# A change to a kernel

A Trainium2 kernel in raw Bass. Each change is traced through the code before it is run; then its result is given, and at the end why.

## The inputs

From the reference program:

~~~python
kernel_name = 'mk_adaln_d4_jaxref_r8_b0ee57'
~~~

The reference program's inputs, by name, type and shape:

~~~text
L0_attn_x: float32 [2, 1024, 128]
L0_attn_in_proj_w: float32 [4, 384, 128]
L0_attn_in_proj_b: float32 [4, 384]
L0_attn_out_proj_w: float32 [4, 128, 128]
L0_attn_out_proj_b: float32 [4, 128]
L0_attn_ffn1_w: float32 [4, 512, 128]
L0_attn_ffn1_b: float32 [4, 512]
L0_attn_ffn2_w: float32 [4, 128, 512]
L0_attn_ffn2_b: float32 [4, 128]
L0_attn_ln1_w: float32 [4, 128]
L0_attn_ln1_b: float32 [4, 128]
L0_attn_ln2_w: float32 [4, 128]
L0_attn_ln2_b: float32 [4, 128]
L0_attn_final_w: float32 [128]
L0_attn_final_b: float32 [128]
L0_ffn_gate_w: float32 [16, 128]
L0_ffn_expert_w: float32 [16, 128, 128]
L0_ffn_expert_b: float32 [16, 128]
L0_c: float32 [2, 128]
L0_wmod: float32 [128, 768]
L1_attn_Wq: float32 [128, 128]
L1_attn_bq: float32 [128]
L1_attn_Wk: float32 [128, 128]
L1_attn_bk: float32 [128]
L1_attn_Wv: float32 [128, 128]
L1_attn_bv: float32 [128]
L1_attn_Wo: float32 [128, 128]
L1_attn_bo: float32 [128]
L1_attn_nrope_freq: float32 [1]
L1_ffn_router_w: float32 [8, 128]
L1_ffn_router_bias: float32 [8]
L1_ffn_sw1: float32 [128, 256]
L1_ffn_sw3: float32 [128, 256]
L1_ffn_sw2: float32 [256, 128]
L1_ffn_ew1: float32 [8, 128, 128]
L1_ffn_ew2: float32 [8, 128, 128]
L1_c: float32 [2, 128]
L1_wmod: float32 [128, 768]
L2_attn_diff: float32 [4, 128, 128]
L2_attn_h_in_proj_w: float32 [512, 128]
L2_attn_h_conv_w: float32 [256, 4]
L2_attn_h_conv_b: float32 [256]
L2_attn_h_x_proj_w: float32 [40, 256]
L2_attn_h_dt_proj_w: float32 [256, 8]
L2_attn_h_dt_proj_b: float32 [256]
L2_attn_h_A_log: float32 [256, 16]
L2_attn_h_D_param: float32 [256]
L2_attn_h_out_proj_w: float32 [128, 256]
L2_attn_d_in_proj_w: float32 [512, 128]
L2_attn_d_conv_w: float32 [256, 4]
L2_attn_d_conv_b: float32 [256]
L2_attn_d_x_proj_w: float32 [40, 256]
L2_attn_d_dt_proj_w: float32 [256, 8]
L2_attn_d_dt_proj_b: float32 [256]
L2_attn_d_A_log: float32 [256, 16]
L2_attn_d_D_param: float32 [256]
L2_attn_d_out_proj_w: float32 [128, 256]
L2_ffn_gate_w: float32 [8, 128]
L2_ffn_gate_b: float32 [8]
L2_ffn_w1: float32 [8, 128, 128]
L2_ffn_b1: float32 [8, 128]
L2_ffn_w2: float32 [8, 128, 128]
L2_ffn_b2: float32 [8, 128]
L2_ffn_w3: float32 [8, 128, 128]
L2_ffn_b3: float32 [8, 128]
L2_c: float32 [2, 128]
L2_wmod: float32 [128, 768]
L3_attn_Wq: float32 [128, 128]
L3_attn_bq: float32 [128]
L3_attn_Wk: float32 [128, 128]
L3_attn_bk: float32 [128]
L3_attn_Wv: float32 [128, 128]
L3_attn_bv: float32 [128]
L3_attn_Wo: float32 [128, 128]
L3_attn_bo: float32 [128]
L3_ffn_router_w1: float32 [128, 128]
L3_ffn_router_w2: float32 [128, 16]
L3_ffn_w1: float32 [16, 128, 256]
L3_ffn_w2: float32 [16, 128, 256]
L3_ffn_w3: float32 [16, 256, 128]
L3_c: float32 [2, 128]
L3_wmod: float32 [128, 768]
~~~

## The kernel

This version passes the check below. Parts that the changes do not touch are left out, as marked.

~~~python
from contextlib import ExitStack, contextmanager
import numpy as np
import concourse.bass as bass
from concourse import mybir
F32 = mybir.dt.float32
BF16 = mybir.dt.bfloat16
U32 = mybir.dt.uint32
ALU = mybir.AluOpType
ACT = mybir.ActivationFunctionType
AX_X = mybir.AxisListType.X
P = 128
B, T = 2, 1024
N = B * T
CH = 512
NCH = N // CH
NBLK = N // P
HEADS, DH = 16, 8
# ... lines 18 to 24 left out
GROUP = 4
NGRP = HEADS // GROUP
# ... lines 27 to 47 left out
def phase(nc, *names):
    with ExitStack() as ctx:
        sems = [ctx.enter_context(nc.semaphore(n)) for n in names]
        with nc.Block(no_gpsimd_drain=True) as block:
            yield (block, *sems)
        numbers = sorted(s.num for s in sems)
        cuts = [i for i in range(1, len(numbers)) if numbers[i] != numbers[i - 1] + 1]
        for a, b in zip([0, *cuts], [*cuts, len(numbers)]):
            nc.all_engine_barrier(sems_to_clear=range(numbers[a], numbers[b - 1] + 1))
def chunk(t, c):
    return t[:, c * CH:(c + 1) * CH]
# ... lines 59 to 63 left out
    def sb(name, shape, dt=F32):
        return ctx.enter_context(sbuf(nc, name, shape, dt))
    M.x = sb("x_T", [P, N])
    M.h = sb("h_T", [P, N])
    M.mean = sb("mean_weights", [P, P])
    M.ident = sb("ident", [P, P])
    M.ones = sb("ones_weights", [P, P])
    M.identb = sb("ident_bf16", [P, P], BF16)
    M.mask_kq = sb("mask_kq", [P, P], BF16)
    M.mask_row = sb("mask_row", [P, T])
    M.eps = sb("eps", [P, 1])
    M.mod = sb("mod", [P, 4, 6, B])
    M.ps = ctx.enter_context(nc.psum_tensor("ps", [P, 8, CH], F32))
# ... lines 77 to 87 left out
        pos = tmp.enter_context(sbuf(nc, "positions", [P, T], F32))
        ang = tmp.enter_context(sbuf(nc, "angle", [P, T], F32))
        half = tmp.enter_context(sbuf(nc, "half_angle", [P, T], F32))
# ... lines 91 to 167 left out
                step(dve.tensor_copy(c(8), rcol("turn")))
# ... lines 169 to 200 left out
class Plan:
# ... lines 202 to 206 left out
        self.NT = len(self.tasks)
        self.kbs = [4 * half + 4 for _, _, half, _ in self.tasks]
        self.slot, self.use = [], []
        seen = [0, 0]
        for _, _, half, _ in self.tasks:
# ... lines 212 to 217 left out
        half = self.tasks[tau][2]
# ... lines 219 to 224 left out
        self.task_first, self.task_end, at = [], [], 0
# ... lines 226 to 235 left out
        half = self.tasks[tau][2]
# ... lines 237 to 252 left out
    def lay_steps(self):
        NQ = 4 * self.layers + 4
        items = [self.side_items(q) for q in range(NQ)]
        at, ready = [0] * NQ, [0.0 if q < 4 else None for q in range(NQ)]
# ... lines 257 to 304 left out
        def add(task=None, t=None, units=(), first=(0, 0), cost=0.0):
# ... lines 306 to 329 left out
        turned = 0
# ... lines 331 to 343 left out
        done = 0.0
# ... lines 345 to 370 left out
        for s, step in enumerate(self.steps):
# ... lines 372 to 409 left out
        self.splits, total, self.split_at = [], 0, {}
# ... lines 411 to 457 left out
    def __init__(self, layers, ffn, rotate, slots, bias_rows, col, weights_at, affine, gain=None, tables=None, loads=()):
        self.layers, self.ffn, self.rotate, self.col = layers, ffn, rotate, col
        self.slots, self.bias_rows = slots, bias_rows
        self.weights_at, self.affine, self.gain, self.tables, self.loads = weights_at, affine, gain, tables, loads
def decoder(nc, M, D, F, W=None):
    SLOTS = F.slots
    plan = Plan(F.layers, F.ffn, F.rotate, SLOTS)
    col = F.col
    steps, tasks = plan.steps, plan.tasks
    S2_BANK, RING, O_BANK, SIDE = 3, 3, 6, 7
    ROWS = 4 * GROUP
    with ExitStack() as tmp:
        def sb(name, shape, dt=F32):
            return tmp.enter_context(sbuf(nc, name, shape, dt))
# ... lines 472 to 480 left out
        turned = sb("max_rows", [3 * ROWS, 2, P], BF16)
# ... lines 482 to 489 left out
        hid = sb("ffn_hidden", [P, 4, CH]) if F.ffn else None
        turn_a = sb("turn_plain", [P, CH]) if F.rotate else None
        turn_b = sb("turn_swapped", [P, CH]) if F.rotate else None
        update = sb("o_update", [P, 2, CH]) if F.gain else None
# ... lines 494 to 632 left out
                def turn(v, tau):
                    pe.wait_ge(max_split, plan.splits[tau])
                    if v >= RING:
                        pe.wait_ge(unit_done, v - RING + 1)
                    pe.matmul(M.ps[0:3 * ROWS, S2_BANK + v % RING, 0:P], m3[:, tau % 2].rearrange("p c r -> p (c r)"),
                              M.identb[:], start=True, stop=True).then_inc(s2_ready, 1)
# ... lines 639 to 840 left out
                def turn(v, tau):
                    act.wait_ge(s2_ready, v + 1)
                    if tau >= 2:
                        half = tasks[tau - 2][2]
                        act.wait_ge(rows_in[half][plan.slot[tau - 2]], 48 * (plan.use[tau - 2] + 1))
                    act.activation(turned[:, tau % 2, :], M.ps[0:3 * ROWS, S2_BANK + v % RING, 0:P],
                                   ACT.Copy).then_inc(unit_done, 1)
# ... lines 848 to 971 left out
def transformer(nc, M, D):
    with ExitStack() as ctx:
        W = ctx.enter_context(sbuf(nc, "l0_weights", [P, 2, L0_WIDTH], F32))
# ... lines 975 to 1017 left out
    def done(ins):
        ins.then_inc(sem, 1)
        count[0] += 1
        eng.wait_ge(sem, count[0])
    return done
class Norm:
    SIGNALS = ("mean_ready", "centred", "squared", "var_ready", "var_saved", "power_set", "rstd_ready", "rstd_spread",
               "scaled", "normed")
    PER = CH // P
    def __init__(self, nc, M, ctx, src, dst, scale, shift, mean_banks=(0, 1), spread_banks=(6, 7, 0, 1)):
        self.M, self.src, self.dst, self.scale_of, self.shift_of = M, src, dst, scale, shift
# ... lines 1029 to 1083 left out
        act.activation(chunk(self.dst, c), chunk(self.sqr, c), ACT.Identity, bias=self.shift_of(c // 2),
                       scale=self.scale_of(c // 2)).then_inc(self.normed, 1)
class Router:
    SIGNALS = ("ids_made", "logits_ready", "shifted", "exped", "chain", "parted", "turned", "gates_in")
    TURN_BANKS = (0, 1, 6, 7)
    def __init__(self, nc, M, D, ctx, E, kind, router, bias=None, full=False, bank=6):
        def sb(name, shape, dt=F32):
            return ctx.enter_context(sbuf(nc, name, shape, dt))
        self.bank = bank
        self.M, self.E, self.kind, self.router, self.bias = M, E, kind, router, bias
        self.lg = sb("logits", [P, NBLK, E])
        self.pr = sb("scores", [P, NBLK, E])
        self.sel = sb("selected", [P, NBLK, E])
        self.one = [sb("first_hot", [P, NBLK, E]), sb("second_hot", [P, NBLK, E])]
        self.stat = sb("row_stat", [P, NBLK])
        self.ok = sb("row_ok", [P, NBLK])
        self.top = sb("top8", [P, NBLK, 8])
        self.idx = sb("top8_at", [P, NBLK, 8], U32)
        self.idxf = sb("top8_at_f", [P, NBLK, 8])
# ... lines 1103 to 1108 left out
        self.rows = sb("spread_rows", [96, 16, P], BF16)
# ... lines 1110 to 1133 left out
        E, lg, pr, sel, one, stat, ok, top = (self.E, self.lg, self.pr, self.sel, self.one, self.stat, self.ok, self.top)
        w, w3 = self.w, self.w3
        done = steps(dve, self.chain)
# ... lines 1137 to 1185 left out
    def turn(self, pe, c):
        if c == 0:
            pe.wait_ge(self.parted, 1)
        for k in range(4):
            blk, at = 4 * c + k, slice(k * P, (k + 1) * P)
            if self.full is not None:
                pe.matmul(self.M.ps[96:96 + self.E, self.TURN_BANKS[c], at], self.w[:, blk, :], self.M.ident[:],
                          start=True, stop=True)
            mm = pe.matmul(self.M.ps[0:96, self.TURN_BANKS[c], at], self.w3[:, blk, :], self.M.identb[:], start=True,
                           stop=True)
        mm.then_inc(self.turned, 1)
# ... lines 1197 to 1203 left out
def moe_l0(nc, M, D):
    E, K, R, AHEAD, SINGLE = 16, 8, 24, 20, 10
# ... lines 1206 to 1208 left out
        def sb(name, shape, dt=F32):
            return ctx.enter_context(sbuf(nc, name, shape, dt))
# ... lines 1211 to 1399 left out
def moe_l1(nc, M, D):
    E, S = 8, 2
    with ExitStack() as ctx:
        def sb(name, shape, dt=F32):
            return ctx.enter_context(sbuf(nc, name, shape, dt))
        up = sb("experts_up", [P, E, P])
        down = sb("experts_down", [P, E, P])
# ... lines 1407 to 1411 left out
        silu = sb("shared_silu", [P, 2, CH])
        hid = sb("expert_hidden", [P, NCH * E, CH])
# ... lines 1414 to 1549 left out
def moe_l2(nc, M, D):
    E, TURN_AT = 8, 12
    with ExitStack() as ctx:
        def sb(name, shape, dt=F32):
            return ctx.enter_context(sbuf(nc, name, shape, dt))
        w = sb("experts", [P, 3, E, P])
        bias = sb("expert_bias", [P, 2, E])
# ... lines 1557 to 1560 left out
        R = 3
# ... lines 1562 to 1566 left out
        with phase(nc, *Norm.SIGNALS, *Router.SIGNALS, "small_in", "weights_in", "up1", "relu1", "up2", "relu2",
                   "spread_ready", "weighed_ready", "down_ready", "added") as (block, *sems):
            norm.attach(sems[:n])
            G.attach(sems[n:n + r])
            small_in, weights_in, up1, relu1, up2, relu2, spread_ready, weighed_ready, down_ready, added = sems[n + r:]
# ... lines 1572 to 1695 left out
def attn_l3(nc, M, D):
    with ExitStack() as ctx:
        W = ctx.enter_context(sbuf(nc, "l3_weights", [P, L3_WIDTH]))
        xpos = ctx.enter_context(sbuf(nc, "xpos", [P, 4, T]))
        def col(l, name):
# ... lines 1701 to 1706 left out
        loads = [(W[:], D["l3_weights"]), (xpos[:].rearrange("p k t -> p (k t)"), D["xpos"])]
# ... lines 1708 to 1718 left out
def attn_l1(nc, M, D):
# ... lines 1720 to 1723 left out
    with ExitStack() as ctx:
        def sb(name, shape, dt=F32):
            return ctx.enter_context(sbuf(nc, name, shape, dt))
        W = sb("l1_weights", [P, L1_WIDTH])
        def col(name):
# ... lines 1729 to 1735 left out
        ones = sb("ones", [P, P], BF16)
        units = [(what, c) for c in range(NCH) for what in range(2)]
        with ExitStack() as tmp:
            plain = tmp.enter_context(sbuf(nc, "plain", [P, 2, CH]))
            turned = tmp.enter_context(sbuf(nc, "turned", [P, 2, CH]))
# ... lines 1741 to 1815 left out
        with ExitStack() as tmp:
# ... lines 1817 to 1841 left out
            with phase(nc, *[f"rows_in{s}" for s in range(NS1)], "s1_ready", "s1_done", "joined", "side_ready", "side_free",
# ... lines 1843 to 1850 left out
                def _(pe):
# ... lines 1852 to 1867 left out
                    def turn(s):
                        side_free_for("turn", s)
                        pe.wait_ge(joined, s + 1)
                        pe.transpose(M.ps[0:H1 * 4, SIDE, 0:P], rowmax[:, s % 2, :], M.ident[:]).then_inc(side_ready, 1)
                    def second(u):
# ... lines 1873 to 1881 left out
                        bank = S2_BANK + 2 * (u % 2)
# ... lines 1883 to 1899 left out
                    def total(s):
# ... lines 1901 to 1933 left out
                def _(act):
# ... lines 1935 to 1939 left out
                    for u in range(NS1 * QB):
# ... lines 1941 to 1945 left out
                        bank = S2_BANK + 2 * (u % 2)
                        act.activation(prob[:, u % PROBS, :, :], M.ps[:, bank:bank + 2, :], ACT.Exp,
                                       scale=DH1 ** -0.5).then_inc(exp_done, 1)
# ... lines 1949 to 2053 left out
DI, NS, TAPS, RANK = 2, 16, 4, 8
# ... lines 2055 to 2059 left out
def mamba(nc, M, D):
    PAD = TAPS - 1
    IN_BANKS = (2, 4, 6, 0)
    with ExitStack() as ctx:
        def sb(name, shape, dt=F32):
            return ctx.enter_context(sbuf(nc, name, shape, dt))
        W = sb("l2_weights", [P, L2_WIDTH])
        def col(name, k=0, w=None):
# ... lines 2068 to 2091 left out
        with ExitStack() as tmp:
# ... lines 2093 to 2098 left out
            with phase(nc, *Norm.SIGNALS, "weights_in", "padded", "in_ready", "copied0", "copied1", "gated", "tap", "silu_done", "dbl_ready",
# ... lines 2100 to 2168 left out
                def _(act):
# ... lines 2170 to 2174 left out
                    def gates(b):
                        for d in range(DI):
                            for c in range(2):
                                act.wait_ge(in_ready, 8 * b + 4 + 2 * d + c + 1)
                                act.activation(chunk(gate[:, d, :], 2 * b + c), M.ps[:, IN_BANKS[DI + d] + c, :],
                                               ACT.Silu).then_inc(gated, 1)
                    def silu(d, b):
                        act.wait_ge(tap, TAPS * (DI * b + d + 1))
                        act.activation(part(u, d, b), part(conv, d, b), ACT.Silu,
                                       bias=col("conv_b", d, 1)).then_inc(silu_done, 1)
                    def dbl_copy(b):
                        for c in range(2):
                            act.wait_ge(dbl_ready, 2 * b + c + 1)
                            act.activation(chunk(dbl, 2 * b + c), M.ps[0:96, 4 + 2 * b + c, :],
                                           ACT.Copy).then_inc(dbl_copied, 1)
                    def biases(d, b, pre):
                        act.wait_ge(step_ready, 4 * b + 2 * d + 2)
                        act.activation(pre[:, d, :], M.ps[:, 2 * d:2 * d + 2, :].rearrange("p a t -> p (a t)"),
                                       ACT.Identity, bias=col("dt_b", d, 1)).then_inc(biased, 1)
# ... lines 2194 to 2209 left out
                    for d in range(DI):
                        act.wait_ge(abs_done, d + 1)
                        act.activation(ex[:, d, :], ex[:, d, :], ACT.Exp, scale=-1.0).then_inc(exp_done, 1)
                    act.activation(negA[:], col("a_log"), ACT.Exp).then_inc(a_ready, 1)
                    act.wait_ge(padded, 1)
                    for d in range(DI):
                        act.wait_ge(exp_done, d + 1)
                        act.activation(part(slope, d, 0), ex[:, d, :], ACT.Identity, bias=minus[:],
                                       scale=0.5).then_inc(slope_ready, 1)
# ... lines 2219 to 2225 left out
                def _(dve):
# ... lines 2227 to 2232 left out
                    def convolve(d, b):
# ... lines 2234 to 2236 left out
                        for k in range(TAPS):
                            at = L2_COLS["conv_w"][0] + d * TAPS + k
# ... lines 2239 to 2267 left out
        with ExitStack() as tmp:
            def tb(name, shape, dt=F32):
                return tmp.enter_context(sbuf(nc, name, shape, dt))
            R, BR = 3, 3
# ... lines 2272 to 2279 left out
            with phase(nc, *[f"b_in{s}" for s in range(BR)], *[f"c_in{s}" for s in range(BR)], "decay_ready", "inflow_ready", "scanned", "read",
                       "summed", "y_ready", "weighted0", "weighted1", "out_ready", "added", "abs_done", "exp_done",
                       "plus", "slope_ready", "log_done", "chain", "delta_ready", "du_ready") as (block, *sems):
                b_in, c_in = sems[:BR], sems[BR:2 * BR]
                (decay_ready, inflow_ready, scanned, read, summed, y_ready, weighted0, weighted1, out_ready,
                 added, abs_done, exp_done, plus, slope_ready, log_done, chain, delta_ready, du_ready) = sems[2 * BR:]
# ... lines 2286 to 2297 left out
                def _(pe):
                    def gather(i):
# ... lines 2300 to 2307 left out
                        mm.then_inc(summed, 1)
# ... lines 2309 to 2321 left out
                def _(act):
                    for i in range(LAST):
# ... lines 2324 to 2329 left out
                        act.activation(M.ps[:, 2 * (i % 2):2 * (i % 2) + 2, :].rearrange("p a t -> p (a t)"),
                                       part(delta, d, b), ACT.Exp,
                                       scale=negA[:, d * NS + n:d * NS + n + 1]).then_inc(decay_ready, 1)
                        if i in (1, 2):
                            act.activation(ex[:, i - 1, :], pre1[:, i - 1, :], ACT.Abs).then_inc(abs_done, 1)
                        elif i in (3, 4):
                            act.wait_ge(abs_done, i - 2)
                            act.activation(ex[:, i - 3, :], ex[:, i - 3, :], ACT.Exp, scale=-1.0).then_inc(exp_done, 1)
                        elif i in (5, 6):
                            act.wait_ge(exp_done, i - 4)
                            act.activation(part(slope, i - 5, 1), ex[:, i - 5, :], ACT.Identity, bias=minus[:],
                                           scale=0.5).then_inc(slope_ready, 1)
# ... lines 2342 to 2369 left out
                def _(dve):
# ... lines 2371 to 2379 left out
                    def read_out(i):
# ... lines 2381 to 2384 left out
                        if i >= R:
                            dve.wait_ge(summed, i - R + 1)
                        dve.tensor_tensor(hc[:, i % R, :], st[:, i % R, :], csb[:, g % BR, :], ALU.mult).then_inc(read, 1)
                    def total(b):
                        for d in range(DI):
                            dve.wait_ge(summed, DI * (NS * (b + 1) - 1) + d + 1)
# ... lines 2391 to 2393 left out
                    for i in range(LAST + 1):
# ... lines 2395 to 2406 left out
                        elif i == HALF + 2:
                            total(0)
                    total(1)
# ... lines 2410 to 2412 left out
                    for c in range(NCH):
                        dve.wait_ge(out_ready, c + 1)
                        dve.scalar_tensor_tensor(chunk(M.x, c), M.ps[:, c, :], M.mod[:, 2, 2, c // 2:c // 2 + 1],
                                                 chunk(M.x, c), ALU.mult, ALU.add)
class ExpertsL3:
    E, F = 16, 2
    def __init__(self, nc, ctx, D):
        self.up = ctx.enter_context(sbuf(nc, "l3_gate_and_value", [P, 2, self.E, self.F, P]))
        self.down = ctx.enter_context(sbuf(nc, "l3_down", [P, self.E, self.F, P]))
        self.loads = [(self.up[:].rearrange("p k e f d -> p (k e f d)"), D["l3_up"]),
                      (self.down[:].rearrange("p e f d -> p (e f d)"), D["l3_down"])]
def moe_l3(nc, M, D, out):
    E, F, CAP = 16, 2, 32
    ROWS = 64
    SEL = E * CAP
# ... lines 2428 to 2477 stand in the diff
                for dst, src in X.loads:
                    sp.dma_start(dst, src).then_inc(experts_in, 16)
                for c in range(NCH):
                    sp.wait_ge(x_ready, c + 1)
                    sp.dma_start(chunk(out, c), chunk(M.x, c)).then_inc(stored, 16)
                sp.wait_ge(stored, 16 * NCH)
            @block.gpsimd
            def _(pool):
                norm.set_power(pool)
                pool.iota(tokid[:], pattern=[[P, QB]], base=0, channel_multiplier=1,
                          allow_small_or_imprecise_dtypes=True).then_inc(made, 1)
                pool.iota(pos[:], pattern=[[1, T]], base=0, channel_multiplier=0,
                          allow_small_or_imprecise_dtypes=True).then_inc(made, 1)
                pool.memset(ones[:], 1.0).then_inc(made, 1)
# ... lines 2492 to 2494 left out
            def _(pe):
                for c in range(NCH):
                    norm.mean(pe, c)
                for c in range(NCH):
                    norm.variance(pe, c)
                for c in range(NCH):
                    norm.spread_back(pe, c)
                pe.wait_ge(router_in, 16)
                for c in range(NCH):
# ... lines 2504 to 2582 stand in the diff
                    norm.square(act, c)
                for c in range(NCH):
                    norm.finish(act, c)
# ... lines 2586 to 2620 stand in the diff
                    norm.save_var(dve, c)
# ... lines 2622 to 2641 stand in the diff
                            diag[:, k, b, :].rearrange("p (e s) -> p e s", s=CAP),
                            vals[:].unsqueeze(1).to_broadcast([ROWS, E, CAP]),
# ... lines 2644 to 2654 stand in the diff
                    if blk == 0:
                        dve.wait_ge(spread_ready, b + 1)
                    if k >= 4:
# ... lines 2658 to 2688 stand in the diff
    _used.clear()
    with ExitStack() as ctx:
        M = Memory()
        for name in ("q_rows", "k_rows"):
            D = {**D, name: nc.dram_tensor(name, (2, 3, DH, NGRP, B, 2, GROUP, CH), BF16, kind="Internal").ap()}
        D = {**D, "sum_rows": nc.dram_tensor("sum_rows", (2, HEADS, CH), F32, kind="Internal").ap()}
        D = {**D, "o_rows": nc.dram_tensor("o_rows", (2, NGRP, P, CH), F32, kind="Internal").ap()}
# ... lines 2696 to 2702 left out
def constants():
    import math
    bf = np.dtype("bfloat16")
    pos = np.arange(T)
    k_aux = np.zeros((9, T), np.float32)
    k_aux[0:3] = (pos // P) * P
    k_aux[3:6] = pos % P
    k_aux[6:9] = -1.0
    base = 2.0 ** (-2.0 ** (-(math.log2(HEADS) - 3)))
    slopes = (base ** np.arange(1, HEADS + 1)).astype(np.float32)
# ... lines 2713 to 2717 left out
    for i, part in enumerate((hi, mid, lo)):
# ... lines 2719 to 2736 left out
    rows = np.repeat(np.arange(DH), NGRP * GROUP)
# ... lines 2738 to 2741 left out
def layout(i):
# ... lines 2743 to 2774 left out
    col = lambda n: i["L3_attn_" + n][:, None]
    wq, wk, wv = (i["L3_attn_" + n].T for n in ("Wq", "Wv", "Wk"))
    a["l3_weights"] = np.concatenate([
        wq[:, perm], wq[:, swap], wk[:, perm], wk[:, swap], wv, np.broadcast_to(i["L3_attn_bk"], (P, P)),
        i["L3_attn_Wo"].T, col("bq")[perm], col("bq")[swap], col("bv")[perm], col("bv")[swap], col("bo")], 1)
# ... lines 2780 to 2783 left out
    bits = [((j >> k) & 1).astype(np.float32)[:, None] for k in range(4)]
    turn = np.where(spatial, 2 * np.pi / (T - 1), 0.0).astype(np.float32)[:, None]
    sign = np.where(spatial, np.where(dim < 48, 1.0, -1.0), 0.0).astype(np.float32)[:, None]
    g = {n: i["L1_attn_" + n] for n in ("Wq", "Wk", "Wv", "Wo", "bq", "bk", "bv", "bo")}
    a["l1_weights"] = np.concatenate([
        g["Wq"], g["Wq"][:, swap1], g["Wk"], g["Wk"][:, swap1], g["Wv"], np.broadcast_to(g["bv"], (P, P)), g["Wo"],
        g["bq"][:, None], g["bq"][swap1, None], g["bk"][:, None], g["bk"][swap1, None], g["bo"][:, None],
        np.broadcast_to(i["L1_attn_nrope_freq"], (P, 1)), *bits, turn, sign], 1)
    m = {n: i["L2_attn_h_" + n] for n in ("in_proj_w", "conv_w", "conv_b", "x_proj_w", "dt_proj_w", "dt_proj_b",
                                          "A_log", "D_param", "out_proj_w")}
    tiles = lambda v: v.reshape(DI, P, -1).transpose(1, 0, 2).reshape(P, -1)
    xproj = np.zeros((DI * P, 96), np.float32)
    xproj[:, 0:RANK] = m["x_proj_w"][0:RANK].T
    xproj[:, 32:32 + NS] = m["x_proj_w"][RANK:RANK + NS].T
    xproj[:, 64:64 + NS] = m["x_proj_w"][RANK + NS:].T
    dtproj = np.zeros((P, DI * P), np.float32)
    dtproj[0:RANK] = m["dt_proj_w"].T
# ... lines 2801 to 2809 stand in the diff
    return {k: np.ascontiguousarray(v) for k, v in a.items()}
def kernel(**inputs):
    import concourse.bacc as bacc
    from concourse.bass_utils import run_bass_kernel_spmd
    nc = bacc.Bacc("TRN2", target_bir_lowering=False, num_devices=1)
    arrays = layout(inputs)
# ... lines 2816 to 2820 left out
    return np.ascontiguousarray(r.results[0]["out"].T).reshape(B, T, P)
~~~

## The check

Each version is built for the chip and then run in the instruction-level simulator with its race detector on. The run must end, and the outputs must be finite and agree with the reference within bounds. A version can fail by a data race, a semaphore race, a deadlock, NaN or inf, wrong values, a read of memory that it has not written, or a refusal by the build. The simulator fills memory that was never written with NaN and refuses most reads of bytes that still belong to an earlier tile. The race detector takes semaphore waits and drains, with what follows from them, as order. Queue order serves between TensorE's matmuls and transposes, except in the row-tile case below; on another engine it does not order a compute instruction's write after an earlier compute instruction's read, whatever the distance. It also counts as data races, when nothing orders them, two engines on one PSUM bank and 32-partition quadrant, reads included; two matmuls from different row tiles of one tiling mode into one bank and quadrant; and two Pool instructions in which different Q7 cores both read or both write the same 16 partitions, the cores being counted from each operand's start partition. A wait on an engine's compute instruction covers its earlier compute instructions. Most reads of SBUF or PSUM bytes last written under another tensor's name are refused, padding included.

## Change 1, to the kernel above

~~~diff
--- before.py
+++ after.py
@@ -2428,50 +2428,62 @@
     EG = P // CAP
     K = E // EG
     NT = B * CAP
-    GE = CH // (F * NT)
+    GE = 2
+    STEPS = E // GE
+    UP = GE * F * NT
+    DOWN = GE * NT
     R1_BANKS = (2, 3, 6, 7)
-    LOGIT_BANK, AT_BANK, WEIGHT_BANK, COL_BANK = 4, 6, 4, 0
+    LOGIT_BANK, SMALL_BANK, AT_BANK = 4, 5, 6
+    UP_BANK, DOWN_BANK, TURN_BANK, OUT_BANKS = 2, 6, 7, (0, 1, 4, 5)
+    MOVED = P
     ROUNDS = CAP // 8
-    ROWS_PER = B * K // (E // GE)
-    LAST_OF = {(b, g): B * ((g * EG + EG - 1) // GE) + b + 1 for b in range(B) for g in range(K)}
     with ExitStack() as ctx:
         def sb(name, shape, dt=F32):
             return ctx.enter_context(sbuf(nc, name, shape, dt))
         X = ExpertsL3(nc, ctx, D)
         norm = Norm(nc, M, ctx, M.x, M.h, lambda b: M.mod[:, 3, 4, b:b + 1], lambda b: M.mod[:, 3, 3, b:b + 1])
-        idxb = sb("chosen_at", [P, B, SEL])
-        wb = sb("chosen_weight", [P, B, SEL])
-        icol = sb("chosen_at_col", [P, B * K])
+        cols = sb("chosen_cols", [P, 2, B * K])
         xtok = sb("h_by_token", [P, NBLK, P])
         tokid = sb("token_ids", [P, QB])
         pos = sb("positions", [P, T])
-        ysel = sb("chosen_out", [P, B, SEL])
-        router = sb("router", [P, P + 32])
+        ysel = sb("chosen_out", [P, K, B, P])
+        router = sb("router", [P, 2 * P])
         r1 = sb("router_hidden", [P, N])
-        pr = sb("probs", [ROWS, T])
-        work = sb("probs_left", [ROWS, T])
-        stat = sb("row_stat", [ROWS, 4])
+        expd = sb("half_exp", [P, CH])
+        work = sb("logits_left", [P, CH])
+        cand = sb("half_top32", [P, 2 * CAP + 1])
+        at = sb("half_top32_at", [P, CAP], U32)
+        stat = sb("row_stat", [P, 8])
+        later = sb("from_second_half", [ROWS, CAP])
+        step = sb("index_step", [ROWS, CAP])
+        idxf = sb("top32_at", [ROWS, CAP])
         top = sb("top32", [ROWS, CAP])
-        idx = sb("top32_at", [ROWS, CAP], U32)
-        idxf = sb("top32_at_f", [ROWS, CAP])
         diag = sb("diagonal", [ROWS, 2, B, SEL])
         ones = sb("ones", [ROWS, P])
         hot = sb("one_hot", [P, 4, SEL])
         xsel = sb("chosen_in", [P, B, E, CAP])
-        silu = sb("silu_gate", [P, 2, CH])
-        hid = sb("hidden", [P, 2, CH])
+        silu = sb("silu_gate", [P, 2, UP])
+        hid = sb("hidden", [P, 2, UP])
         rows = sb("one_hot_rows", [P, B * K, T])
-        yT = sb("chosen_out_rows", [P, B * K, P])
-        with phase(nc, *Norm.SIGNALS, "router_in", "experts_in", "made", "r1_ready", "r1_done", "logits_ready", "max_ready",
-                   "exped", "chain", "diag_ready", "spread_ready", "at_copied", "weight_copied", "cols_ready", "cols_copied",
-                   "xturned", "xturned_copied", "rows_ready", "turned", "turned_copied", "scattered", "hot_ready",
-                   "gathered", "xsel_ready", "gate_ready", "value_ready", "silu_ready", "hidden_ready", "down_ready",
-                   "weighed", "x_ready", "stored") as (block, *sems):
+        yT = sb("chosen_out_rows", [P, K, B, P])
+        own = slice(0, CAP)
+        own_at = slice(CAP, 2 * CAP)
+        moved = M.ps[0:ROWS, SMALL_BANK, MOVED + CAP - 1:MOVED - 1:-1]
+        moved_at = M.ps[0:ROWS, SMALL_BANK, MOVED + 2 * CAP - 1:MOVED + CAP - 1:-1]
+        moved_top = M.ps[0:ROWS, SMALL_BANK, MOVED:MOVED + 1]
+        moved_sum = M.ps[0:ROWS, SMALL_BANK, MOVED + 2 * CAP:MOVED + 2 * CAP + 1]
+        low, exp_own, exp_moved, part_sum, total, scale, half_low = (stat[0:ROWS, k:k + 1] for k in range(7))
+        chosen_sum = stat[0:ROWS, 7:8]
+        with phase(nc, *Norm.SIGNALS, "router_in", "experts_in", "made", "r1_ready", "r1_done", "logits_ready", "low_ready",
+                   "summed", "chain", "moved_ready", "top_ready", "exped", "diag_ready", "spread_ready", "xturned",
+                   "xturned_copied", "hot_ready", "gathered", "xsel_ready", "at_cols", "weight_cols", "cols_copied",
+                   "rows_ready", "up_ready", "silu_ready", "hidden_ready", "down_ready", "y_saved", "turned",
+                   "turned_copied", "scattered", "x_ready", "stored") as (block, *sems):
             norm.attach(sems[:len(Norm.SIGNALS)])
-            (router_in, experts_in, made, r1_ready, r1_done, logits_ready, max_ready, exped, chain, diag_ready,
-             spread_ready, at_copied, weight_copied, cols_ready, cols_copied, xturned, xturned_copied, rows_ready, turned,
-             turned_copied, scattered, hot_ready, gathered, xsel_ready, gate_ready, value_ready, silu_ready,
-             hidden_ready, down_ready, weighed, x_ready, stored) = sems[len(Norm.SIGNALS):]
+            (router_in, experts_in, made, r1_ready, r1_done, logits_ready, low_ready, summed, chain, moved_ready, top_ready,
+             exped, diag_ready, spread_ready, xturned, xturned_copied, hot_ready, gathered, xsel_ready, at_cols, weight_cols,
+             cols_copied, rows_ready, up_ready, silu_ready, hidden_ready, down_ready, y_saved, turned,
+             turned_copied, scattered, x_ready, stored) = sems[len(Norm.SIGNALS):]
             @block.sync
             def _(sp):
                 sp.dma_start(router[:], D["l3_router"]).then_inc(router_in, 16)
@@ -2504,79 +2516,102 @@
                     pe.wait_ge(norm.normed, c + 1)
                     pe.matmul(M.ps[:, R1_BANKS[c], :], router[:, 0:P], chunk(M.h, c), start=True,
                               stop=True).then_inc(r1_ready, 1)
-                for c in range(NCH):
-                    b = c // 2
-                    pe.wait_ge(r1_done, c + 1)
-                    mm = pe.matmul(M.ps[32 * b:32 * b + 32, LOGIT_BANK + c % 2, :], router[:, P:P + 32], chunk(r1, c),
-                                   start=True, stop=True)
+                for half in range(2):
+                    for b in range(B):
+                        c = 2 * b + half
+                        pe.wait_ge(r1_done, c + 1)
+                        mm = pe.matmul(M.ps[ROWS * half:ROWS * (half + 1), LOGIT_BANK, :],
+                                       router[:, P + ROWS * b:P + ROWS * (b + 1)], chunk(r1, c), start=b == 0,
+                                       stop=b == B - 1)
                 mm.then_inc(logits_ready, 1)
-                pe.wait_ge(chain, 3 * ROUNDS - 2)
+                pe.wait_ge(chain, 3 * ROUNDS - 5)
                 for blk in range(NBLK):
                     mm = pe.transpose(M.ps[:, blk // 4, (blk % 4) * P:(blk % 4 + 1) * P],
                                       M.h[:, blk * P:(blk + 1) * P], M.ident[:])
                     if blk % 4 == 3:
                         mm.then_inc(xturned, 1)
+                pe.wait_ge(summed, 1)
+                pe.wait_ge(chain, 3 * ROUNDS)
+                pe.matmul(M.ps[0:ROWS, SMALL_BANK, MOVED:MOVED + 2 * CAP + 1], M.ident[:, ROWS:P], cand[:], start=True,
+                          stop=True).then_inc(moved_ready, 1)
                 pe.wait_ge(made, 3)
-                for k, bank in enumerate((AT_BANK, WEIGHT_BANK)):
-                    pe.wait_ge(diag_ready, k + 1)
-                    for b in range(B):
-                        pe.matmul(M.ps[:, bank + b, :], ones[:], diag[:, k, b, :], start=True,
-                                  stop=True).then_inc(spread_ready, 1)
+                pe.wait_ge(diag_ready, 1)
+                for b in range(B):
+                    pe.matmul(M.ps[:, AT_BANK + b, :], ones[:], diag[:, 0, b, :], start=True,
+                              stop=True).then_inc(spread_ready, 1)
+                pe.wait_ge(xturned_copied, NBLK // 4)
+                def column(what, k):
+                    b, g = divmod(k, K)
+                    return pe.matmul(M.ps[:, SMALL_BANK, what * B * K + k:what * B * K + k + 1],
+                                     diag[:, what, b, g * P:(g + 1) * P], ones[:, 0:1], start=True, stop=True)
                 for k in range(NBLK):
                     b, blk = divmod(k, QB)
-                    if k == 0:
-                        pe.wait_ge(xturned_copied, NBLK // 4)
                     pe.wait_ge(hot_ready, k + 1)
                     pe.matmul(M.ps[:, b, :], xtok[:, k, :], hot[:, k % 4, :], start=blk == 0,
                               stop=blk == QB - 1).then_inc(gathered, 1)
+                    if k == NBLK - B * K:
+                        pe.wait_ge(exped, 3)
+                    if k >= NBLK - B * K:
+                        mm = column(0, k - (NBLK - B * K))
+                mm.then_inc(at_cols, 1)
                 pe.wait_ge(xsel_ready, B)
-                pe.wait_ge(weight_copied, B)
-                def down(g):
-                    pe.wait_ge(hidden_ready, g + 1)
-                    if g >= 2:
-                        pe.wait_ge(weighed, B * (g - 1))
+                pe.wait_ge(experts_in, 16 * len(X.loads))
+                def up(s):
+                    if s >= 2:
+                        pe.wait_ge(hidden_ready, s - 1)
+                    for which in range(2):
+                        for k in range(GE):
+                            for f in range(F):
+                                col = which * UP + (k * F + f) * NT
+                                mm = pe.matmul(M.ps[:, UP_BANK + s % 2, col:col + NT], X.up[:, which, s * GE + k, f, :],
+                                               xsel[:, :, s * GE + k, :], start=True, stop=True)
+                    mm.then_inc(up_ready, 1)
+                def down(s):
+                    pe.wait_ge(hidden_ready, s + 1)
+                    if s >= 2:
+                        pe.wait_ge(y_saved, s - 1)
+                    if s >= 3 and s % 2:
+                        pe.wait_ge(turned_copied, (s - 1) // 2)
                     for k in range(GE):
                         for f in range(F):
-                            at = (k * F + f) * NT
-                            mm = pe.matmul(M.ps[:, 6 + g % 2, k * NT:(k + 1) * NT], X.down[:, g * GE + k, f, :],
-                                           hid[:, g % 2, at:at + NT], start=f == 0, stop=f == F - 1)
+                            col = (k * F + f) * NT
+                            mm = pe.matmul(M.ps[:, DOWN_BANK + s % 2, k * NT:(k + 1) * NT],
+                                           X.down[:, s * GE + k, f, :], hid[:, s % 2, col:col + NT], start=f == 0,
+                                           stop=f == F - 1)
                     mm.then_inc(down_ready, 1)
-                pe.wait_ge(experts_in, 16 * len(X.loads))
-                for g in range(E // GE):
-                    for which, ready in ((0, gate_ready), (1, value_ready)):
-                        if g >= 2:
-                            pe.wait_ge(silu_ready if which == 0 else hidden_ready, g - 1)
-                        for k in range(GE):
-                            for f in range(F):
-                                at = (k * F + f) * NT
-                                mm = pe.matmul(M.ps[:, 2 + 2 * which + g % 2, at:at + NT],
-                                               X.up[:, which, g * GE + k, f, :], xsel[:, :, g * GE + k, :],
-                                               start=True, stop=True)
-                        mm.then_inc(ready, 1)
-                    if g == 0:
-                        pe.wait_ge(at_copied, B)
+                def turn(g):
+                    pe.wait_ge(y_saved, 2 * g + 2)
+                    if g:
+                        pe.wait_ge(turned_copied, g)
+                    for b in range(B):
+                        mm = pe.transpose(M.ps[:, TURN_BANK, DOWN + b * P:DOWN + (b + 1) * P], ysel[:, g, b, :], M.ident[:])
+                    mm.then_inc(turned, 1)
+                def scatter(g):
+                    pe.wait_ge(turned_copied, g + 1)
+                    pe.wait_ge(rows_ready, B * (g + 1))
+                    for c in range(NCH):
+                        b, half = divmod(c, 2)
+                        mm = pe.matmul(M.ps[:, OUT_BANKS[c], :], yT[:, g, b, :],
+                                       rows[:, b * K + g, half * CH:(half + 1) * CH], start=g == 0, stop=g == K - 1)
+                        if g == K - 1:
+                            mm.then_inc(scattered, 1)
+                for s in range(STEPS):
+                    up(s)
+                    if s == 0:
+                        pe.wait_ge(diag_ready, 2)
                         for k in range(B * K):
-                            b, j = divmod(k, K)
-                            mm = pe.matmul(M.ps[:, COL_BANK, k:k + 1], idxb[:, b, j * P:(j + 1) * P], M.ident[:, 0:1],
-                                           start=True, stop=True)
-                        mm.then_inc(cols_ready, 1)
-                    if g:
-                        down(g - 1)
-                down(E // GE - 1)
-                pe.wait_ge(cols_copied, 1)
-                for k in range(B * K):
-                    b, g = divmod(k, K)
-                    pe.wait_ge(weighed, LAST_OF[(b, g)])
-                    pe.transpose(M.ps[:, b, g * P:(g + 1) * P], ysel[:, b, g * P:(g + 1) * P],
-                                 M.ident[:]).then_inc(turned, 1)
-                for c in range(NCH):
-                    b, half = divmod(c, 2)
-                    pe.wait_ge(turned_copied, b + 1)
-                    for g in range(K):
-                        pe.wait_ge(rows_ready, b * K + g + 1)
-                        mm = pe.matmul(M.ps[:, 2 + c, :], yT[:, b * K + g, :],
-                                       rows[:, b * K + g, half * CH:(half + 1) * CH], start=g == 0, stop=g == K - 1)
-                    mm.then_inc(scattered, 1)
+                            mm = column(1, k)
+                        mm.then_inc(weight_cols, 1)
+                    else:
+                        down(s - 1)
+                    if s >= 3 and s % 2:
+                        turn((s - 3) // 2)
+                    elif s >= 4:
+                        scatter((s - 4) // 2)
+                down(STEPS - 1)
+                scatter(K - 2)
+                turn(K - 1)
+                scatter(K - 1)
             @block.scalar
             def _(act):
                 for c in range(NCH):
@@ -2586,35 +2621,50 @@
                 for c in range(NCH):
                     act.wait_ge(r1_ready, c + 1)
                     act.activation(chunk(r1, c), M.ps[:, R1_BANKS[c], :], ACT.Silu).then_inc(r1_done, 1)
-                act.wait_ge(max_ready, 1)
-                act.activation(pr[:], M.ps[0:ROWS, LOGIT_BANK:LOGIT_BANK + 2, :].rearrange("p a t -> p (a t)"), ACT.Exp,
-                               bias=stat[:, 0:1], accum_out=stat[:, 2:3]).then_inc(exped, 1)
+                act.wait_ge(chain, 1)
+                act.activation(stat[:, 6:7], cand[:, 0:1], ACT.Copy, scale=-1.0).then_inc(low_ready, 1)
+                act.wait_ge(low_ready, 1)
+                act.wait_ge(chain, 3)
+                act.activation(expd[:], M.ps[:, LOGIT_BANK, :], ACT.Exp, bias=stat[:, 6:7],
+                               accum_out=cand[:, 2 * CAP:2 * CAP + 1]).then_inc(summed, 1)
                 for k in range(NBLK // 4):
                     act.wait_ge(xturned, k + 1)
                     act.activation(xtok[:, 4 * k:4 * k + 4, :].rearrange("p n d -> p (n d)"), M.ps[:, k, :],
                                    ACT.Copy).then_inc(xturned_copied, 1)
-                for b in range(B):
-                    act.wait_ge(spread_ready, B + b + 1)
-                    act.activation(wb[:, b, :], M.ps[:, WEIGHT_BANK + b, :], ACT.Copy).then_inc(weight_copied, 1)
+                act.wait_ge(top_ready, 1)
+                act.activation(exp_own, cand[0:ROWS, 0:1], ACT.Exp, bias=low).then_inc(exped, 1)
+                act.activation(exp_moved, moved_top, ACT.Exp, bias=low).then_inc(exped, 1)
+                act.activation(top[:], top[:], ACT.Exp, bias=low, accum_out=chosen_sum).then_inc(exped, 1)
+                act.activation(expd[:, 0:1], pos[:, 0:1], ACT.Silu)
                 for b in range(B):
                     act.wait_ge(gathered, QB * (b + 1))
                     act.activation(xsel[:, b].rearrange("p e s -> p (e s)"), M.ps[:, b, :],
                                    ACT.Copy).then_inc(xsel_ready, 1)
-                for b in range(B):
-                    act.activation(idxb[:, b, :], M.ps[:, AT_BANK + b, :], ACT.Copy).then_inc(at_copied, 1)
-                for g in range(E // GE):
-                    act.wait_ge(gate_ready, g + 1)
-                    if g >= 2:
-                        act.wait_ge(hidden_ready, g - 1)
-                    act.activation(silu[:, g % 2, :], M.ps[:, 2 + g % 2, :], ACT.Silu).then_inc(silu_ready, 1)
-                for b in range(B):
-                    act.wait_ge(turned, K * (b + 1))
-                    act.activation(yT[:, b * K:(b + 1) * K, :].rearrange("p k d -> p (k d)"), M.ps[:, b, :],
+                def save_down(s):
+                    act.wait_ge(down_ready, s + 1)
+                    half = slice((s % 2) * GE * CAP, (s % 2 + 1) * GE * CAP)
+                    act.activation(ysel[:, s // 2, :, half].rearrange("p b (e s) -> p b e s", s=CAP),
+                                   M.ps[:, DOWN_BANK + s % 2, 0:DOWN].rearrange(
+                                       "p (e b s) -> p b e s", b=B, s=CAP), ACT.Copy).then_inc(y_saved, 1)
+                def save_turn(g):
+                    act.wait_ge(turned, g + 1)
+                    act.activation(yT[:, g].rearrange("p b d -> p (b d)"),
+                                   M.ps[:, TURN_BANK, DOWN:DOWN + B * P],
                                    ACT.Copy).then_inc(turned_copied, 1)
+                for s in range(STEPS):
+                    act.wait_ge(up_ready, s + 1)
+                    if s >= 2:
+                        act.wait_ge(hidden_ready, s - 1)
+                    act.activation(silu[:, s % 2, :], M.ps[:, UP_BANK + s % 2, 0:UP], ACT.Silu).then_inc(silu_ready, 1)
+                    if s:
+                        save_down(s - 1)
+                    if s >= 3 and s % 2:
+                        save_turn((s - 3) // 2)
+                save_down(STEPS - 1)
+                save_turn(K - 1)
             @block.vector
             def _(dve):
                 done = steps(dve, chain)
-                logits = M.ps[0:ROWS, LOGIT_BANK:LOGIT_BANK + 2, :].rearrange("p a t -> p (a t)")
                 for c in range(NCH):
                     norm.center(dve, c)
                 for c in range(NCH):
@@ -2622,20 +2672,20 @@
                 for c in range(NCH):
                     norm.scale(dve, c)
                 dve.wait_ge(logits_ready, 1)
-                done(dve.reduce_max(stat[:, 1:2], logits, AX_X))
-                dve.tensor_scalar(stat[:, 0:1], stat[:, 1:2], -1.0, None, ALU.mult).then_inc(max_ready, 1)
-                dve.wait_ge(exped, 1)
-                done(dve.reciprocal(stat[:, 2:3], stat[:, 2:3]))
-                done(dve.tensor_scalar(pr[:], pr[:], stat[:, 2:3], None, ALU.mult))
-                left = pr
+                left = M.ps[:, LOGIT_BANK, :]
                 for r in range(ROUNDS):
                     part = slice(8 * r, 8 * r + 8)
-                    done(dve.max(top[:, part], left[:]))
-                    done(dve.max_index(idx[:, part], top[:, part], left[:]))
+                    done(dve.max(cand[:, part], left))
+                    done(dve.max_index(at[:, part], cand[:, part], left))
                     if r < ROUNDS - 1:
-                        done(dve.match_replace(work[:], top[:, part], left[:], -1.0))
-                        left = work
-                done(dve.tensor_copy(idxf[:], idx[:]))
+                        done(dve.match_replace(work[:], cand[:, part], left, -3.0e38))
+                        left = work[:]
+                done(dve.tensor_copy(cand[:, own_at], at[:]))
+                dve.wait_ge(moved_ready, 1)
+                done(dve.tensor_tensor(later[:], cand[0:ROWS, own], moved, ALU.is_lt))
+                done(dve.scalar_tensor_tensor(step[:], moved_at, float(CH), cand[0:ROWS, own_at], ALU.add, ALU.subtract))
+                done(dve.tensor_tensor(step[:], step[:], later[:], ALU.mult))
+                done(dve.tensor_tensor(idxf[:], step[:], cand[0:ROWS, own_at], ALU.add))
                 def diagonals(k, vals):
                     for b in range(B):
                         ins = dve.tensor_tensor(
@@ -2644,11 +2694,10 @@
                             wide(M.ident[0:ROWS, 32 * b:32 * b + E], CAP), ALU.mult)
                     ins.then_inc(diag_ready, 1)
                 diagonals(0, idxf)
-                done(dve.reduce_sum(stat[:, 3:4], top[:], AX_X))
-                done(dve.tensor_scalar(stat[:, 3:4], stat[:, 3:4], 1e-9, None, ALU.add))
-                done(dve.reciprocal(stat[:, 3:4], stat[:, 3:4]))
-                done(dve.tensor_scalar(top[:], top[:], stat[:, 3:4], None, ALU.mult))
-                diagonals(1, top)
+                done(dve.tensor_tensor(scale, cand[0:ROWS, 0:1], moved_top, ALU.max))
+                done(dve.tensor_scalar(low, scale, -1.0, None, ALU.mult))
+                done(dve.tensor_copy(part_sum, moved_sum))
+                dve.tensor_tensor(top[:], cand[0:ROWS, own], moved, ALU.max).then_inc(top_ready, 1)
                 dve.wait_ge(made, 3)
                 for k in range(NBLK):
                     b, blk = divmod(k, QB)
@@ -2658,31 +2707,32 @@
                         dve.wait_ge(gathered, k - 3)
                     dve.tensor_scalar(hot[:, k % 4, :], M.ps[:, AT_BANK + b, :], tokid[:, blk:blk + 1], None,
                                       ALU.is_equal).then_inc(hot_ready, 1)
-                dve.wait_ge(weight_copied, B)
-                for g in range(E // GE):
-                    dve.wait_ge(silu_ready, g + 1)
-                    dve.wait_ge(value_ready, g + 1)
-                    if g >= 2:
-                        dve.wait_ge(down_ready, g - 1)
-                    dve.tensor_tensor(hid[:, g % 2, :], silu[:, g % 2, :], M.ps[:, 4 + g % 2, :],
+                dve.wait_ge(exped, 3)
+                done(dve.tensor_tensor(part_sum, part_sum, exp_moved, ALU.mult))
+                done(dve.scalar_tensor_tensor(total, cand[0:ROWS, 2 * CAP:2 * CAP + 1], exp_own, part_sum, ALU.mult, ALU.add))
+                done(dve.scalar_tensor_tensor(scale, total, 1e-9, chosen_sum, ALU.mult, ALU.add))
+                done(dve.reciprocal(scale, scale))
+                done(dve.tensor_scalar(top[:], top[:], scale, None, ALU.mult))
+                diagonals(1, top)
+                for s in range(STEPS):
+                    dve.wait_ge(silu_ready, s + 1)
+                    if s >= 2:
+                        dve.wait_ge(down_ready, s - 1)
+                    dve.tensor_tensor(hid[:, s % 2, :], silu[:, s % 2, :], M.ps[:, UP_BANK + s % 2, UP:2 * UP],
                                       ALU.mult).then_inc(hidden_ready, 1)
-                    if g == 0:
-                        dve.wait_ge(cols_ready, 1)
-                        dve.tensor_copy(icol[:], M.ps[:, COL_BANK, 0:B * K]).then_inc(cols_copied, 1)
+                    if s == 0:
+                        dve.wait_ge(at_cols, 1)
+                        dve.wait_ge(weight_cols, 1)
+                        dve.tensor_copy(cols[:].rearrange("p a k -> p (a k)"),
+                                        M.ps[:, SMALL_BANK, 0:2 * B * K]).then_inc(cols_copied, 1)
                         dve.wait_ge(cols_copied, 1)
-                    for k in range(g * ROWS_PER, (g + 1) * ROWS_PER):
-                        dve.tensor_scalar(rows[:, k, :], pos[:], icol[:, k:k + 1], None,
-                                          ALU.is_equal).then_inc(rows_ready, 1)
-                    dve.wait_ge(down_ready, g + 1)
-                    for b in range(B):
-                        es = slice(g * GE * CAP, (g + 1) * GE * CAP)
-                        src = M.ps[:, 6 + g % 2, 0:GE * NT].rearrange("p (e b s) -> p b e s", b=B, s=CAP)[:, b]
-                        dve.tensor_tensor(ysel[:, b, es].rearrange("p (e s) -> p e s", s=CAP), src,
-                                          wb[:, b, es].rearrange("p (e s) -> p e s", s=CAP),
-                                          ALU.mult).then_inc(weighed, 1)
+                    g, b = divmod(s, B)
+                    k = b * K + g
+                    dve.tensor_scalar(rows[:, k, :], pos[:], cols[:, 0, k:k + 1], cols[:, 1, k:k + 1], ALU.is_equal,
+                                      ALU.mult).then_inc(rows_ready, 1)
                 for c in range(NCH):
                     dve.wait_ge(scattered, c + 1)
-                    dve.scalar_tensor_tensor(chunk(M.x, c), M.ps[:, 2 + c, :], M.mod[:, 3, 5, c // 2:c // 2 + 1],
+                    dve.scalar_tensor_tensor(chunk(M.x, c), M.ps[:, OUT_BANKS[c], :], M.mod[:, 3, 5, c // 2:c // 2 + 1],
                                              chunk(M.x, c), ALU.mult, ALU.add).then_inc(x_ready, 1)
 def program(nc, D, out):
     stages = [transformer, moe_l0, attn_l1, moe_l1, mamba, moe_l2, attn_l3]
@@ -2801,9 +2851,10 @@
     a["l2_weights"] = np.concatenate([
         m["in_proj_w"].T, tiles(xproj), dtproj, tiles(m["out_proj_w"].T), tiles(m["conv_w"]), tiles(m["conv_b"]),
         tiles(m["dt_proj_b"]), tiles(m["A_log"]), tiles(m["D_param"])], 1)
-    rw2 = np.zeros((P, 32), np.float32)
-    rw2[:, 0:16] = i["L3_ffn_router_w2"]
-    a["l3_router"] = np.concatenate([i["L3_ffn_router_w1"], rw2], 1)
+    rw2 = np.zeros((P, B, 64), np.float32)
+    for b in range(B):
+        rw2[:, b, 32 * b:32 * b + 16] = i["L3_ffn_router_w2"]
+    a["l3_router"] = np.concatenate([i["L3_ffn_router_w1"], rw2.reshape(P, -1)], 1)
     byp = lambda w: w.reshape(16, P, -1).transpose(1, 0, 2).reshape(P, -1)
     a["l3_up"] = np.concatenate([byp(i["L3_ffn_w1"]), byp(i["L3_ffn_w2"])], 1)
     a["l3_down"] = i["L3_ffn_w3"].reshape(16, 2, P, P).transpose(2, 0, 1, 3).reshape(P, -1)
~~~

### Trace

1. Hunks in order.
 - Constants: GE=2, STEPS=8, UP=256, DOWN=128, banks SMALL 5, AT 6/7, UP 2/3, DOWN 6/7, TURN 7, OUT (0,1,4,5), MOVED=128.
 - Buffers: `cols`, `expd`, `cand` [128,65], `at`, `stat` [128,8], `later`, `step`; reshaped `ysel`, `yT`, `router`, `silu`, `hid`. New semaphores `low_ready`, `summed`, `moved_ready`, `top_ready`, `at_cols`, `weight_cols`, `y_saved` and others.
 - PE: logits split over partition halves of bank 4, a move matmul into bank 5, column matmuls into bank 5, and new `up`/`down`/`turn`/`scatter`.
 - ACT: negated half maximum, half exp, three small exps, a one-column Silu of `pos`, `save_down`, `save_turn`.
 - DVE: top-32 per half, merge, weights, `hid`, `rows`, final add.
 - Host: `l3_router` becomes 128 + 2*64 = 256 columns.

2. Logits. For half 0, c=0 then c=2 write partitions 0..63 of bank 4, with start at b=0 and stop at b=1. Half 1 uses c=1 and c=3 on partitions 64..127. Weight block b holds w2 in columns 32b..32b+15 and zeros elsewhere, so the sum puts batch 0 in rows 0..15 and batch 1 in rows 32..47, with zero in the rest. Does the second half's start clear the first half's bits? The clear goes by bank and quadrant, and the halves lie in different quadrants. Closed. Router width 256 matches `sb("router", [P, 2 * P])`.

3. Chain counts on DVE. Round 0 gives 1, 2, 3; round 1 gives 4, 5, 6; round 2 gives 7, 8, 9; round 3 gives 10, 11; the index copy gives 12. `pe.wait_ge(chain, 3 * ROUNDS)` is 12, so `cand` 0..63 is written. Column 64 comes from `accum_out=cand[:, 2 * CAP:...]`, covered by `summed`. All 65 columns exist before the move matmul.

4. Does ACT's exp over bank 4 meet DVE's reads of bank 4? `left` is PSUM for the three operations of round 0 only, and ACT has `act.wait_ge(chain, 3)`. From round 1 DVE reads `work`. Closed. The bias `stat[:, 6:7]` is awaited through `low_ready`.

5. Merge. The move brings rows 64..127 of `cand` to rows 0..63 of bank 5, columns 128..192. `moved` runs 159 down to 128 and `moved_at` 191 down to 160, 32 elements each. Own values descend and the reversed ones ascend, so the elementwise maximum selects the top 32 of the union. The index is own_at + later*(moved_at + 512 - own_at), right for the second half. Each DVE instruction has at most one PSUM tensor input. Whether the slicing accepts a step of -1 is builder behaviour that the lines do not show; the Vector page does name step ±1 for the engine.

6. Weights. total = sum_own*exp_own + sum_moved*exp_moved, and scale = 1/(1e-9*total + chosen_sum). This equals the old normalisation after multiplying through by total. `exped` >= 3 covers the three exps. `low` and `part_sum` precede `top_ready` on DVE, each with a completed `done`.

7. Bank 5 later. The first `column(0, .)` is at k=8, after `pe.wait_ge(exped, 3)`, so ACT's read of `moved_top` is complete. DVE's last read precedes `hot_ready`, which PE awaits. Columns 0..7 and 8..15 are written with start; the clear removes bits, not data. DVE reads them after `at_cols` and `weight_cols`, and `scatter(0)` into bank 5 waits for `rows_ready` 2, which follows that read. Closed.

8. The unsignalled ACT line `act.activation(expd[:, 0:1], pos[:, 0:1], ACT.Silu)`. Its write follows the earlier `expd` write: that one signals `summed`, PE waits for it before `moved_ready`, DVE waits for that before `top_ready`, and ACT waits for `top_ready`. The write is ordered.
 Who writes `pos`, and what orders this read? Pool does: `pool.iota(pos[:], ...).then_inc(made, 1)`, the second `made` increment. ACT has no wait on `made` in its own stream.
 Through PE: `pe.wait_ge(made, 3)` stands after the `moved_ready` matmul, and the `xturned` transposes stand earlier still. ACT's last waits before the Silu are `xturned` 4 and `top_ready`.
 Through DVE: `dve.wait_ge(made, 3)` stands after the `top_ready` instruction, and before it DVE waits on `logits_ready`, its own chain, `moved_ready` and Norm signals.

9. Could Norm supply the order? `norm.set_power(pool)` is issued before the iotas, so a wait on `power_set` covers Pool work up to that instruction and not the later iota. Norm's inner lines are left out, but it attaches only its own SIGNALS, and `made` is not among them. The SP stream shows no Pool wait that returns to ACT before the Silu. The Pool iota write of `pos` and this ACT read have no path between them. In the old text `pos` was read only by DVE's `rows`, after the DVE wait on `made`; this is a moved first read.

10. Does any later wait rescue it? `act.wait_ge(gathered, 8)` carries `made` through `hot_ready`, but it follows the Silu. The result is discarded, so no value depends on the read; the access itself remains unordered.

11. Expert loop. s=0: `up(0)` to bank 2. s=2: `up(2)` waits `hidden_ready` 1, freeing bank 2. ACT reads UP columns 0..255, then DVE reads 256..511 after `silu_ready`, so the two do not share the bank in time. `down(3)`, at s=4, writes bank 7 after `turned_copied` 1; `turn(0)` at s=3 waits `y_saved` 2. `down(5)` waits 2 and `down(7)` waits 3. The tail is `scatter(2)`, `turn(3)` after `y_saved` 8, and `scatter(3)`.

12. Deadlock? ACT at s=3 runs `save_down(2)` and then `save_turn(0)`; PE issues `up(3)`, `down(2)`, `turn(0)`, the last needing only `y_saved` 2. At k=8 PE waits `exped` 3, which needs only `top_ready`; DVE at k=12 waits `gathered` 9. No cycle.

13. Scatter sums g=0..3 into OUT banks 0, 1, 4, 5, which nothing else writes between. Banks 0 and 1 were freed by `xsel_ready`, bank 4 by `summed`. `rows` index k=b*K+g with g=s//2 agrees with B*(g+1) increments.

14. Weighing: arithmetic and counts of the main dataflow hold. The negative-step slice leaves a small build risk. The fault that stands is Pool's iota into `pos` against ACT's table-warming read of `pos[:, 0:1]`. A detector that accepts only semaphore waits and drains would report it on every schedule, whatever the real distance in time. The forecast is a data race.

Verdict before the run: it fails with a data race (chance of passing: 10 in 100).

### Result

The version passed the check. It also gave the right result on a Trainium2 chip.

## Why change 1 passed

A near version failed with a data race:

~~~text
PsumBankConflict: PSUM bank conflict (core 0): Activation READ(ps) and the earlier DVE READ(ps) both use PSUM bank 4, partitions 0-31, and nothing orders them: the earlier instruction is DVE instruction #4233 and engine Activation is only synchronized with DVE instructions through #4232.
Prior Instruction I-31506 : DVE MaxIndex wait:S[chain]>=1 out=[dt.uint32@sb_half_top32_at_1_set:[[32, 128], [1, 8]]] in=[dt.float32@sb_half_top32_1_set:[[65, 128], [1, 8]], dt.float32@ps_set+2048:[[4096, 128], [1, 512]]]  update:S[chain]++1
[cut]
~~~

From that version to this one (the hunks that bear on the fault; 9 others are left out):

~~~diff
--- before.py
+++ after.py
@@ -2622,4 +2625,5 @@
                 act.activation(stat[:, 6:7], cand[:, 0:1], ACT.Copy, scale=-1.0).then_inc(low_ready, 1)
                 act.wait_ge(low_ready, 1)
+                act.wait_ge(chain, 3)
                 act.activation(expd[:], M.ps[:, LOGIT_BANK, :], ACT.Exp, bias=stat[:, 6:7],
                                accum_out=cand[:, 2 * CAP:2 * CAP + 1]).then_inc(summed, 1)
~~~

The easiest break is bank 4. DVE reads the logits there in round 0 through `left = M.ps[:, LOGIT_BANK, :]`, and ACT reads the same bank for the half exp. In this version `act.wait_ge(chain, 3)` stands before that exp. Round 0's `max`, `max_index` and `match_replace` raise `chain` to 1, 2 and 3. After the third, `left = work[:]` moves DVE off PSUM, so the two engines never share the bank.

The near version lacks only that wait at this place. Its last order from DVE was `act.wait_ge(chain, 1)`, which covers `max` alone. The message says exactly this: the prior instruction is DVE MaxIndex, I-31506, #4233, reading `ps_set+2048`, and ACT is synchronized only through #4232. The ACT instruction is cut from the message; it is likely the exp, since the first Copy reads `cand` and not `ps`.

The rule, from the message and the check, is that two engines on one bank and quadrant need order, reads included. The PSUM page says read against read also raises the collision error on trn2 and mostly returns wrong data.

The Silu read of `pos` is likely ordered through Pool's later Norm work, which the `rstd_ready` chain carries to ACT. No message shows that path.

The trace in hindsight. Step 9 went wrong, and steps 10 and 14 rest on it. What step 8 lists of the waits in ACT, PE and DVE is true, but it does not look at Pool's later work. It said the wait on `power_set` "covers Pool work up to that instruction and not the later iota" and concluded "have no path between them". That assumed, unchecked, that Pool signals nothing in Norm after the iotas.

The printed calls speak against it. PE has `mean`, `variance`, `spread_back`; ACT has `square`, `finish`; DVE has `center`, `save_var`, `scale`. None of these names computes the power between `var_saved` and `rstd_ready`, and `norm.set_power(pool)` puts the exponent on Pool. The power step is therefore likely Pool's, queued after the iotas. The check says a wait on an engine's compute instruction covers its earlier compute instructions, so `rstd_ready`, then the spread, scale, router and `top_ready` chain would carry `pos` to ACT without any wait on `made`.

Step 14's claim of a report on every schedule is false by the result. Step 4 did find the line that matters, with the right counts, and the counts in steps 3, 7, 11 and 12 recount correctly.

To carry over. Before calling a read of a Pool-written buffer unordered, look for any later Pool compute instruction whose completion reaches the reader, not only the buffer's own semaphore. When a second engine starts reading a PSUM bank, make its wait count cover the first engine's last read of that bank.
